# A change to a kernel

A Trainium2 kernel in raw Bass. Each change is traced through the code before it is run; then its result is given, and at the end why.

## The inputs

From the reference program:

~~~python
kernel_name = 'mk_flamingo_gated_d1_seqx_r4_28e059'
~~~

The reference program's inputs, by name, type and shape:

~~~text
x: float32 [16, 256, 512]
ctx_2048: float32 [16, 256, 512]
g_xattn: float32 [1]
g_ffn: float32 [1]
L0_xattn_time_decay: float32 [512]
L0_xattn_time_first: float32 [512]
L0_ffn_router: float32 [512, 8]
L0_ffn_w_up_gate: float32 [8, 512, 704]
L0_ffn_w_down: float32 [8, 352, 512]
L0_ffn_shared_w_up_gate: float32 [512, 2816]
L0_ffn_shared_w_down: float32 [1408, 512]
~~~

## The kernel

This version passes the check below. Parts that the changes do not touch are left out, as marked.

~~~python
from contextlib import ExitStack
import concourse.bass as bass
from concourse import mybir
F32, F16, U32 = mybir.dt.float32, mybir.dt.float16, mybir.dt.uint32
ALU, ACT, AX = mybir.AluOpType, mybir.ActivationFunctionType, mybir.AxisListType
P = 128
BATCH, STEPS, D = 16, 256, 512
KT = D // P
TILES = BATCH * STEPS // P
GT = 4
GROUPS = TILES // GT
NTOK = TILES * P
SEG = P + 1
E, TOPK, I, J = 8, 2, 352, 1408
# ... lines 15 to 19 left out
IM = [min(P, I - P * m) for m in range(IT)]
JT = J // P
EPS = 1e-5
WS = 2.0 ** 7
HS = 2.0 ** 4
TRASH = E * CAP
SLOTS = JT + GT
WCH = 2 * KT + IT
# ... lines 28 to 33 stand in the diff
    with es:
        def sb(name, shape, dt):
            return es.enter_context(nc.sbuf_tensor(name, shape, dt))
        def pb(name, shape):
            return es.enter_context(nc.psum_tensor(name, shape, F32))
        def sem(name):
            return es.enter_context(nc.semaphore(name))
        xln_d = nc.dram_tensor("xln_d", (NTOK, D), F32, kind="Internal").ap()
        slot_out_d = nc.dram_tensor("slot_out_d", (E * CAP, D), F32, kind="Internal").ap()
        slot_tok_d = nc.dram_tensor("slot_tok_d", (TRASH + TOPK * NTOK, 1), F32, kind="Internal").ap()
        acc = sb("acc", [P, TILES * D], F32)
        wreg = sb("wreg", [P, JT * 3 * 1024], F16)
        hreg = sb("hreg", [P, JT * 2 * 512], F16)
# ... lines 47 to 49 left out
        sU = wreg[:, 0:JT * 2048].rearrange("p (m g h k c) -> p m g h k c", m=JT, g=2, h=2, k=KT)
        sD = wreg[:, JT * 2048:JT * 3072].rearrange("p (j h c) -> p j h c", j=JT, h=2)
        hh = hreg[:, :].rearrange("p (j h t) -> p j h t", j=JT, h=2)
# ... lines 53 to 59 left out
        ctxb = [carve(D) for _ in range(2)]
        kbuf = carve(D)
        ek = carve(D)
        xln = [carve(D) for _ in range(2)]
        scan_in = carve(2 * KT * SEG).rearrange("p (n k s) -> p n k s", n=2, k=KT)
        scan_out = carve(2 * KT * SEG).rearrange("p (n k s) -> p n k s", n=2, k=KT)
        nd = carve(2 * D).rearrange("p (n k t) -> p n k t", n=2, k=KT)
# ... lines 67 to 73 left out
        wst = [carve(D) for _ in range(2)]
# ... lines 75 to 87 left out
        rowid = sb("rowid", [P, TILES], F32)
# ... lines 89 to 100 left out
        topv = sb("topv", [P, TILES * 2], F32)
        topi = sb("topi", [P, TILES * 2], F32)
        wcomb = sb("wcomb", [P, TOPK, TILES], F32)
        cslot = sb("cslot", [P, TILES * 2], U32)
# ... lines 105 to 117 left out
        valid = sb("valid", [P, 2, TILES], F32)
        wtmp = sb("wtmp", [P, 2, TILES], F32)
# ... lines 120 to 123 left out
        PT = pb("PT", [P, 512])
# ... lines 125 to 130 left out
        bn1 = sem("bn1"); var1 = sem("var1"); rstd1 = sem("rstd1")
        k_norm = sem("k_norm"); k_turned = sem("k_turned"); v_turned = sem("v_turned"); v_used = sem("v_used")
        ek_ready = sem("ek_ready"); k1_ready = sem("k1_ready"); k2_ready = sem("k2_ready")
        kv_steps = sem("kv_steps"); nd_ready = sem("nd_ready")
        carried = sem("carried"); scanned = sem("scanned"); summed = sem("summed")
        rcp_done = sem("rcp_done"); y_done = sem("y_done"); y_turned = sem("y_turned"); x2_done = sem("x2_done")
        bn2 = sem("bn2"); var2 = sem("var2"); rstd2 = sem("rstd2"); xln_ready = sem("xln_ready")
        xln_stored = [sem(f"xln_stored{r}") for r in range(2)]
        x_turned = sem("x_turned"); xhi_ready = sem("xhi_ready"); xlo_ready = sem("xlo_ready")
        logits_ready = sem("logits_ready"); logits_taken = sem("logits_taken"); top_steps = sem("top_steps")
        wu_in = [sem(f"wu_in{r}") for r in range(4)]
        wd_in = [sem(f"wd_in{r}") for r in range(3)]
        wu_hi = sem("wu_hi"); wu_lo = sem("wu_lo"); wd_hi = sem("wd_hi"); wd_sc = sem("wd_sc"); wd_lo = sem("wd_lo")
# ... lines 144 to 146 left out
        rsteps = sem("rsteps"); pos_ready = sem("pos_ready"); wsteps = sem("wsteps"); tr_steps = sem("tr_steps")
# ... lines 148 to 156 left out
        edown_ready = sem("edown_ready"); ostaged = sem("ostaged")
        ostored = [sem(f"ostored{r}") for r in range(2)]
        cidx_copied = sem("cidx_copied")
        crows = [sem(f"crows{r}") for r in range(4)]
        cfirst = sem("cfirst"); combined = sem("combined"); out_stored = sem("out_stored")
        def acc_tile(c):
            return acc[:, bass.ds(c * D, D)]
        block = es.enter_context(nc.Block())
# ... lines 165 to 174 stand in the diff
                sp.dma_start(acc_tile(c), x_rows[bass.ds(c * P, P), :]).then_inc(in_loaded[r], 16)
                sp.dma_start(ctxb[r], ctx_rows[bass.ds(c * P, P), :]).then_inc(in_loaded[r], 16)
            def attn_group(g, last=False):
                for k in range(GT):
                    c = GT * g + k
                    sp.wait_ge(v_turned, c + 1)
                    if not (last and k >= GT - 2):
                        load_tile(c + 2, k % 2)
                    sp.wait_ge(xln_ready, c + 1)
                    sp.dma_start(xln_d[bass.ds(c * P, P), :], xln[k % 2]).then_inc(xln_stored[k % 2], 16)
# ... lines 185 to 188 left out
            with sp.Fori(0, GROUPS - 1) as n:
                attn_group(n)
            attn_group(GROUPS - 1, last=True)
            sp.wait_ge(slots_sent, 16 * TOPK * TILES)
            sp.dma_start(tokt, slot_tok_d[0:E * CAP, :].rearrange("(a b) o -> a (b o)", b=P)).then_inc(slots_back, 16)
            def load_chunk(e, p, q):
                w = WCH * e + q
                r = (p + q) % 2
                if isinstance(e, int) and w < 2:
                    sp.wait_ge(xlo_ready, TILES)
# ... lines 199 to 212 left out
            with sp.Fori(1, E // 2) as i:
# ... lines 214 to 216 left out
            with sp.Fori(0, GROUPS) as n:
# ... lines 218 to 220 left out
            sp.wait_ge(out_stored, 16 * GROUPS)
            for r in range(2):
                sp.wait_ge(ostored[r], 16 * (E * EC + 1))
                sp.wait_ge(xln_stored[r], 16 * TILES // 2)
            sp.wait_ge(slots_sent, 16 * TOPK * TILES)
        @block.gpsimd
        def _(pool):
# ... lines 228 to 241 left out
            chain(pool.iota(rowid[:, :], pattern=[[P, TILES]], base=0, channel_multiplier=1,
# ... lines 243 to 250 left out
            def wait_alone(s, v):
                pool.wait_ge(s, v)
                pool.sem_inc(pool_waits, 1)
            def inv_std(n, done_v, done_r, c):
                pool.wait_ge(done_v, c + 1)
                pool.tensor_tensor(rstd[:, n:n + 1], ve[:, n:n + 1], mhalf[:, :], ALU.pow).then_inc(done_r, 1)
            def factors(c, k, first):
                ekv = ek.rearrange("p (k t) -> p k t", k=KT)
                pool.wait_ge(ek_ready, c + 1)
                if not (first and k == 0):
                    pool.wait_ge(scanned, c)
                pool.tensor_tensor(scan_in[:, 1, :, 1:SEG], ekv, e12[:, 0, :].unsqueeze(2).to_broadcast([P, KT, P]),
                                   ALU.mult).then_inc(k1_ready, 1)
                if not (first and k == 0):
                    pool.wait_ge(y_done, c)
                pool.tensor_tensor(nd[:, 1], ekv, e12[:, 1, :].unsqueeze(2).to_broadcast([P, KT, P]),
                                   ALU.mult).then_inc(k2_ready, 1)
            def add_states(c):
                pool.wait_ge(nd_ready, c + 1)
                pool.wait_ge(scanned, c + 1)
                pool.tensor_tensor(nd, nd, scan_out[:, :, :, 0:P], ALU.add).then_inc(summed, 1)
            def send_slots(g, t):
                for k in range(TOPK):
                    pool.indirect_dma_start(
                        out=slot_tok_d, out_offset=bass.IndirectOffsetOnAxis(ap=sidx[:, 2 * t + k:2 * t + k + 1], axis=0),
                        in_=stok[:, t:t + 1], in_offset=None).then_inc(slots_sent, 16)
# ... lines 277 to 303 stand in the diff
            pool.wait_ge(gidx_ready, 1)
            pool.wait_ge(hlo_ready, JT * (GROUPS - 1))
            for r in range(2):
                pool.wait_ge(xln_stored[r], 16 * TILES // 2)
            def gather_expert(e, p, first):
                pool.tensor_copy(eidx[:, p, :], gidx[:, bass.ds(ET * e, ET)]).then_inc(eidx_ready, 1)
                wait_alone(eidx_ready, e + 1)
                for s in range(ET):
# ... lines 312 to 318 left out
            with pool.Fori(1, E // 2) as i:
# ... lines 320 to 333 left out
            with pool.Fori(1, GROUPS) as n:
# ... lines 335 to 338 left out
        def _(act):
# ... lines 340 to 344 left out
            ug_v = s_ug.rearrange("(k p) (g m c) -> p g m k c", p=P, g=2, m=JT)
# ... lines 346 to 363 left out
            def split_down_hi(m):
# ... lines 365 to 368 left out
                if m >= 1 and m + 2 < JT:
                    act.wait_ge(wd_lo, m)
                    load_d(m + 2)
            def split_up_hi(m):
                act.wait_ge(wu_in[m % 4], 32 * (m // 4 + 1))
                act.activation(sU[:, m, :, 0], sst_u[:, m % 4], ACT.Copy, scale=WS).then_inc(wu_hi, 1)
                if m >= 1 and m + 3 < JT:
                    act.wait_ge(wu_lo, m)
                    load_u(m + 3)
# ... lines 378 to 384 stand in the diff
                act.wait_ge(x_turned, c + 1)
                act.activation(xT[:, par, 0, :, k * P:(k + 1) * P], PT[:, :].rearrange("p (k t) -> p k t", k=KT),
                               ACT.Copy).then_inc(xhi_ready, 1)
            def shared_hidden(g, gpar, m):
                n = JT * g + m
                r = (gpar + m) % 2
                act.wait_ge(up_ready, n + 1)
                if m >= 2:
                    act.wait_ge(hlo_ready, n - 1)
# ... lines 394 to 418 stand in the diff
                w = WCH * e + q
                r = (p + q) % 2
                act.wait_ge(ew_in[r], 16 * (WCH * half + (WCH * p + q) // 2 + 1))
                if q < 2 * KT:
                    act.activation(eU[p][:, q % 2, 0, q // 2], wst[r][:, 0:I], ACT.Copy, scale=WS).then_inc(ew_hi, 1)
                else:
                    j = q - 2 * KT
                    act.activation(eD[p][0:IM[j], j, 0], wst[r][0:IM[j], :], ACT.Copy, scale=WS).then_inc(ew_hi, 1)
            def gather_hi(e, p, j):
                cc = EC * e + j
                for t in range(2):
                    act.wait_ge(xg_turned, 2 * cc + t + 1)
                    if not (isinstance(e, int) and cc < 2):
                        act.wait_ge(eup_ready, IT * (cc - 1))
                    T = (PT, PR)[t]
                    act.activation(xgT[:, (p + j) % 2, 0, :, t * P:(t + 1) * P],
                                   T[:, :].rearrange("p (k t) -> p k t", k=KT), ACT.Copy).then_inc(xg_hi, 1)
            def expert_hidden(e, p, j, m):
# ... lines 437 to 441 left out
                if not (isinstance(e, int) and n < 2):
# ... lines 443 to 455 left out
            def expert(e, p, half, last=False):
                for j in range(EC):
                    for m in range(IT):
                        q = IT * j + m
                        if not last and q < WCH:
# ... lines 461 to 463 left out
                        elif not last:
# ... lines 465 to 467 left out
                    elif not last:
# ... lines 469 to 472 left out
            act.wait_ge(down_added, TILES - GT)
# ... lines 474 to 477 left out
            with act.Fori(0, E // 2 - 1) as i:
                expert(2 * i, 0, i)
                expert(2 * i + 1, 1, i)
            expert(E - 2, 0, E // 2 - 1)
            expert(E - 1, 1, E // 2 - 1, last=True)
            group(GROUPS - 1, None, 1)
        @block.tensor
        def _(pe):
            def turn(dst, src):
# ... lines 487 to 575 stand in the diff
            pe.wait_ge(rlo, 1)
# ... lines 577 to 587 stand in the diff
                    s = 2 * j + t
                    pe.wait_ge(gathered[t], 16 * cc + 16)
                    if not isinstance(e, int) or cc > 0:
                        pe.wait_ge(xg_lo, 2 * cc)
                    T = (PT, PR)[t]
                    for kt in range(KT):
                        mm = pe.transpose(T[:, kt * P:(kt + 1) * P], xg[s % 2][:, kt * P:(kt + 1) * P], ident[:, :])
                    mm.then_inc(xg_turned, 1)
            def up_chunk(e, p, j):
# ... lines 597 to 600 left out
                for m in range(IT):
# ... lines 602 to 604 left out
                    if not (isinstance(e, int) and n < 2):
# ... lines 606 to 626 left out
            def expert(e, p, last=False):
                for j in range(EC):
                    if j + 1 < EC:
                        up_chunk(e, p, j + 1)
                    elif not last:
# ... lines 632 to 634 left out
                    elif not last:
# ... lines 636 to 638 left out
            pe.wait_ge(rsteps, R_PER * GROUPS)
            pe.transpose(PR[:, 0:E * ET], tokt, ident[0:E * ET, 0:E * ET]).then_inc(slots_turned, 1)
            pe.wait_ge(gidx_ready, 1)
            pe.wait_ge(down_added, TILES - GT)
# ... lines 643 to 645 left out
            with pe.Fori(0, E // 2 - 1) as i:
# ... lines 647 to 649 left out
            expert(E - 1, 1, last=True)
            pe.wait_ge(ostaged, ET * E)
            pe.wait_ge(ehlo_ready, IT * EC * E)
            group(GROUPS - 1, None, 1)
        @block.vector
        def _(dve):
# ... lines 656 to 662 left out
            dve.tensor_scalar(e12[:, 0, :], PR[:, 0:KT], 0.0, -1.0, ALU.max, ALU.mult).then_inc(consts, 1)
# ... lines 664 to 668 left out
            tab_step(dve.tensor_scalar(gates[:, 0:1], gates[:, 3:4], 1.0 / (WS * HS), None, ALU.mult))
            dve.wait_ge(rhi, 1)
            dve.scalar_tensor_tensor(out=rt_w[:, 1], in0=rt_f[:, :, :], scalar=WS, in1=rt_w[:, 0],
                                     op0=ALU.mult, op1=ALU.subtract).then_inc(rlo, 1)
# ... lines 673 to 675 left out
            def wait_alone(s, v):
                dve.wait_ge(s, v)
                dve.sem_inc(dve_waits, 1)
# ... lines 679 to 684 left out
            def stage_a(g, k):
                wait_alone(in_loaded[k % 2], 32 * (2 * g + k // 2 + 1))
                stats(GT * g + k, 0, bn1, var1)
            def stage_b(c, k, first):
                dve.wait_ge(rstd1, c + 1)
                if not (first and k == 0):
                    dve.wait_ge(k_turned, c)
                dve.tensor_scalar(kbuf, acc_tile(c), mv[:, 0, 0:1], rstd[:, 0:1], ALU.subtract, ALU.mult).then_inc(k_norm, 1)
            def stage_g(c, k, first):
                start = k % 2 == 0
                v = PR[:, :].rearrange("p (k t) -> p k t", k=KT)
                if start:
                    dve.memset(scan_in[:, :, :, 0], 0.0).then_inc(carried, 1)
                else:
                    dve.wait_ge(scanned, c)
                    dve.tensor_copy(scan_in[:, :, :, 0], scan_out[:, :, :, P]).then_inc(carried, 1)
                dve.wait_ge(v_turned, c + 1)
                dve.wait_ge(k1_ready, c + 1)
                dve.tensor_tensor(scan_in[:, 0, :, 1:SEG], v, scan_in[:, 1, :, 1:SEG], ALU.mult).then_inc(kv_steps, 1)
                dve.wait_ge(k2_ready, c + 1)
                if not (first and k == 0):
                    dve.wait_ge(y_turned, c)
                dve.tensor_tensor(nd[:, 0], v, nd[:, 1], ALU.mult).then_inc(kv_steps, 1)
                dve.wait_ge(carried, c + 1)
                dve.wait_ge(kv_steps, 2 * c + 2)
                if not (first and k == 0):
                    dve.wait_ge(summed, c)
                if start:
                    dve.tensor_copy(nd[:, 0, :, 0], v[:, :, 0]).then_inc(v_used, 1)
                    dve.memset(nd[:, 1, :, 0], 1.0).then_inc(nd_ready, 1)
                else:
                    dve.sem_inc(v_used, 1)
                    dve.sem_inc(nd_ready, 1)
                for n in range(2):
                    ins = dve.tensor_tensor_scan(scan_out[:, n].rearrange("p k s -> p (k s)"),
                                                 decay.rearrange("p k s -> p (k s)"),
                                                 scan_in[:, n].rearrange("p k s -> p (k s)"), 0.0, ALU.mult, ALU.add)
# ... lines 722 to 730 stand in the diff
                                         op0=ALU.mult, op1=ALU.add).then_inc(x2_done, 1)
                wait_alone(x2_done, c + 1)
                stats(c, 1, bn2, var2)
            def stage_e(g, k, first):
                c = GT * g + k
                dve.wait_ge(rstd2, c + 1)
                if not (first and k < 2):
                    dve.wait_ge(xln_stored[k % 2], 16 * (2 * g + k // 2))
                    dve.wait_ge(x_turned, c - 1)
                dve.tensor_scalar(xln[k % 2], acc_tile(c), mv[:, 1, 0:1], rstd[:, 1:2],
                                  ALU.subtract, ALU.mult).then_inc(xln_ready, 1)
            def stage_f(c, k, par):
                dve.wait_ge(xhi_ready, c + 1)
                dve.tensor_tensor(xT[:, par, 1, :, k * P:(k + 1) * P], PT[:, :].rearrange("p (k t) -> p k t", k=KT),
                                  xT[:, par, 0, :, k * P:(k + 1) * P], ALU.subtract).then_inc(xlo_ready, 1)
            def stage_r(c):
                dve.wait_ge(logits_ready, c + 1)
                dve.tensor_reduce(lt[:, :], PR[:, 0:2 * E].rearrange("p (n e) -> p e n", n=2), AX.X, ALU.add).then_inc(logits_taken, 1)
                wait_alone(logits_taken, c + 1)
                dve.max(top8[:, :], lt[:, :]).then_inc(top_steps, 1)
                wait_alone(top_steps, 4 * c + 1)
                dve.max_index(top8i[:, :], top8[:, :], lt[:, :]).then_inc(top_steps, 1)
                dve.wait_ge(top_steps, 4 * c + 2)
                dve.tensor_copy(topv[:, bass.ds(2 * c, 2)], top8[:, 0:2]).then_inc(top_steps, 1)
                dve.tensor_copy(topi[:, bass.ds(2 * c, 2)], top8i[:, 0:2]).then_inc(top_steps, 1)
            def split_up_lo(m):
                dve.wait_ge(wu_hi, m + 1)
                dve.scalar_tensor_tensor(out=sU[:, m, :, 1], in0=sst_u[:, m % 4], scalar=WS, in1=sU[:, m, :, 0],
                                         op0=ALU.mult, op1=ALU.subtract).then_inc(wu_lo, 1)
            def shared_hidden(g, gpar, m):
                n = JT * g + m
                r = (gpar + m) % 2
# ... lines 763 to 768 stand in the diff
                n = GT * g + t
                dve.wait_ge(down_ready, n + 1)
                dve.scalar_tensor_tensor(out=acc_tile(n), in0=PD[t % 2][:, :], scalar=gates[:, 0:1], in1=acc_tile(n),
                                         op0=ALU.mult, op1=ALU.add).then_inc(down_added, 1)
            def step(g, n, ins):
                ins.then_inc(rsteps, 1)
                wait_alone(rsteps, R_PER * g + n)
            def route_choices(g):
                wait_alone(top_steps, 4 * GT * (g + 1))
                for k in range(TOPK):
                    step(g, 1 + k, dve.tensor_tensor(
                        oh[:, k], topi[:, bass.ds(2 * GT * g, 2 * GT)].rearrange("p (t n) -> p n t", n=2)[:, k].unsqueeze(2)
                        .to_broadcast([P, GT, E]), iotae[:, :].unsqueeze(1).to_broadcast([P, GT, E]), ALU.is_equal))
                step(g, 3, dve.tensor_tensor(ohs[:, :, :], oh[:, 0], oh[:, 1], ALU.add))
                dve.tensor_tensor(ohx[:, 1], ohx[:, 0], ohs[:, 0], ALU.add).then_inc(rsteps, 1)
                dve.wait_ge(rsteps, R_PER * g + 4)
                dve.tensor_tensor(ohx[:, 2], ohx[:, 1], ohs[:, 1], ALU.add).then_inc(rsteps, 1)
                dve.wait_ge(rsteps, R_PER * g + 5)
                dve.tensor_tensor(ohx[:, 3], ohx[:, 2], ohs[:, 2], ALU.add).then_inc(rsteps, 1)
                dve.wait_ge(rsteps, R_PER * g + 6)
            def route_slots(g, first):
                wait_alone(pos_ready, g + 1)
                step(g, 7, dve.tensor_copy(pos[:, :, :], PR[:, 0:GT * E].rearrange("p (t e) -> p t e", e=E)))
                step(g, 8, dve.tensor_tensor(ohx[:, 0], ohx[:, 3], ohs[:, 3], ALU.add))
                for k in range(TOPK):
                    step(g, 9 + k, dve.tensor_tensor(sprod[:, k], oh[:, k], pos[:, :, :], ALU.mult))
                step(g, 11, dve.tensor_reduce(posk[:, :, :], sprod[:, :, :, :], AX.X, ALU.add))
                vg = valid[:, :, bass.ds(GT * g, GT)]
                tg = topi[:, bass.ds(2 * GT * g, 2 * GT)].rearrange("p (t n) -> p n t", n=2)
                step(g, 12, dve.tensor_scalar(vg, posk[:, :, :], float(CAP), None, ALU.is_lt))
                step(g, 13, dve.tensor_scalar(posk[:, :, :], posk[:, :, :], float(CAP - 1), None, ALU.min))
                step(g, 14, dve.scalar_tensor_tensor(out=slot[:, :, :], in0=tg, scalar=float(CAP), in1=posk[:, :, :],
                                                     op0=ALU.mult, op1=ALU.add))
                step(g, 15, dve.tensor_copy(cslot[:, bass.ds(2 * GT * g, 2 * GT)].rearrange("p (t n) -> p n t", n=2),
                                            slot[:, :, :]))
                if not first:
                    wait_alone(slots_sent, 16 * TOPK * GT * g)
                step(g, 16, dve.tensor_copy(stok[:, :], rowid[:, bass.ds(GT * g, GT)]))
                for k in range(TOPK):
                    dve.tensor_scalar(trash[:, k], stok[:, :], float(TRASH + NTOK * k), None, ALU.add).then_inc(tr_steps, 1)
                wait_alone(tr_steps, 5 * g + 2)
                dve.tensor_tensor(slot[:, :, :], slot[:, :, :], trash[:, :, :], ALU.subtract).then_inc(tr_steps, 1)
                wait_alone(tr_steps, 5 * g + 3)
                dve.tensor_tensor(slot[:, :, :], slot[:, :, :], vg, ALU.mult).then_inc(tr_steps, 1)
                wait_alone(tr_steps, 5 * g + 4)
# ... lines 814 to 843 stand in the diff
                        if s < JT:
# ... lines 845 to 859 stand in the diff
                ins.then_inc(wsteps, 1)
                dve.wait_ge(wsteps, nw[0])
            tv = topv[:, :].rearrange("p (t n) -> p n t", n=2)
            wstep(dve.tensor_tensor(wtmp[:, 0], tv[:, 1], tv[:, 0], ALU.subtract))
            wstep(dve.tensor_scalar(wtmp[:, 0], wtmp[:, 0], 1.0 / WS, None, ALU.mult))
            dve.wait_ge(exps, 5)
            wstep(dve.tensor_scalar(wtmp[:, 0], wtmp[:, 1], 1.0, None, ALU.add))
            wstep(dve.reciprocal(wcomb[:, 0, :], wtmp[:, 0]))
            wstep(dve.tensor_tensor(wcomb[:, 1, :], wcomb[:, 0, :], wtmp[:, 1], ALU.mult))
            wstep(dve.scalar_tensor_tensor(out=wcomb[:, :, :], in0=wcomb[:, :, :], scalar=gates[:, 3:4],
                                           in1=valid[:, :, :], op0=ALU.mult, op1=ALU.mult))
            def weights_lo(e, p, q):
# ... lines 872 to 874 left out
                if q < 2 * KT:
                    dve.scalar_tensor_tensor(out=eU[p][:, q % 2, 1, q // 2], in0=wst[r][:, 0:I], scalar=WS,
                                             in1=eU[p][:, q % 2, 0, q // 2], op0=ALU.mult, op1=ALU.subtract).then_inc(ew_lo, 1)
                else:
                    j = q - 2 * KT
                    dve.scalar_tensor_tensor(out=eD[p][0:IM[j], j, 1], in0=wst[r][0:IM[j], :], scalar=WS,
                                             in1=eD[p][0:IM[j], j, 0], op0=ALU.mult, op1=ALU.subtract).then_inc(ew_lo, 1)
            def gather_lo(e, p, j):
                for t in range(2):
                    dve.wait_ge(xg_hi, 2 * (EC * e + j) + t + 1)
                    T = (PT, PR)[t]
# ... lines 886 to 888 left out
            def expert_hidden(e, p, j, m):
# ... lines 890 to 893 left out
                dve.scalar_tensor_tensor(out=esr[r][0:M, :], in0=PU[r][1][0:M, 0:CH], scalar=HS / WS,
                                         in1=esr[r][0:M, :], op0=ALU.mult, op1=ALU.mult).then_inc(eh_ready, 1)
# ... lines 896 to 898 left out
            def expert(e, p, last=False):
                for j in range(EC):
                    for m in range(IT):
                        q = IT * j + m
                        if not last and q < WCH:
# ... lines 904 to 906 left out
                        elif not last:
# ... lines 908 to 910 left out
                    elif not last:
# ... lines 912 to 920 left out
            with dve.Fori(0, E // 2 - 1) as i:
# ... lines 922 to 924 left out
            expert(E - 1, 1, last=True)
            def combine(n, t):
                c = GT * n + t
                dve.wait_ge(crows[t], 32 * (n + 1))
                dve.scalar_tensor_tensor(out=acc_tile(c), in0=cg[t][:, 0, :], scalar=wcomb[:, 0, bass.ds(c, 1)],
                                         in1=acc_tile(c), op0=ALU.mult, op1=ALU.add).then_inc(cfirst, 1)
                dve.wait_ge(cfirst, c + 1)
# ... lines 932 to 937 stand in the diff
                    shared_hidden(GROUPS - 1, 1, s)
                else:
                    add_down(GROUPS - 1, s - JT)
            for t in range(GT):
                combine(GROUPS - 1, t)
_INS = ["x", "ctx_2048", "g_xattn", "g_ffn", "L0_xattn_time_decay", "L0_xattn_time_first", "L0_ffn_router",
        "L0_ffn_w_up_gate", "L0_ffn_w_down", "L0_ffn_shared_w_up_gate", "L0_ffn_shared_w_down"]
def kernel(**inputs):
# ... lines 946 to 950 left out
    for name in _INS:
        a = np.ascontiguousarray(inputs[name])
        arrays[f"in_{name}"] = a
        args.append(nc.dram_tensor(f"in_{name}", a.shape, mybir.dt.from_np(a.dtype), kind="ExternalInput").ap())
    args.append(nc.dram_tensor("out_0", (BATCH, STEPS, D), F32, kind="ExternalOutput").ap())
    build(nc, *args)
    return run(nc, [arrays], core_ids=[0]).results[0]["out_0"]
~~~

## The check

Each version is built for the chip and then run in the instruction-level simulator with its race detector on. The run must end, and the outputs must be finite and agree with the reference within bounds. A version can fail by a data race, a semaphore race, a deadlock, NaN or inf, wrong values, a read of memory that it has not written, or a refusal by the build. The simulator fills memory that was never written with NaN and refuses most reads of bytes that still belong to an earlier tile. The race detector takes semaphore waits and drains, with what follows from them, as order. Queue order serves between TensorE's matmuls and transposes, except in the row-tile case below; on another engine it does not order a compute instruction's write after an earlier compute instruction's read, whatever the distance. It also counts as data races, when nothing orders them, two engines on one PSUM bank and 32-partition quadrant, reads included; two matmuls from different row tiles of one tiling mode into one bank and quadrant; and two Pool instructions in which different Q7 cores both read or both write the same 16 partitions, the cores being counted from each operand's start partition. A wait on an engine's compute instruction covers its earlier compute instructions. Most reads of SBUF or PSUM bytes last written under another tensor's name are refused, padding included.

## Change 1, to the kernel above

~~~diff
--- before.py
+++ after.py
@@ -28,6 +28,7 @@
 TABS = 6
 SPLIT_FIRST = 6
 PMADE = 9
+MID, LATE = 14, 18
 R_PREF, R_PER = 6, 17
 def build(nc, x, ctx_in, g_x, g_f, t_decay, t_first, router, w_ug, w_dn, s_ug, s_dn, out):
     es = ExitStack()
@@ -165,10 +166,13 @@
         x_rows, ctx_rows, out_rows = (t.rearrange("b t d -> (b t) d") for t in (x, ctx_in, out))
         def ups_at(gs, step):
             if gs is None:
-                return [step // 2] if step % 2 == 0 and step // 2 < SPLIT_FIRST else []
+                return [step // 2] if step >= 0 and step % 2 == 0 and step // 2 < SPLIT_FIRST else []
             return [step + SPLIT_FIRST] if isinstance(gs, int) and gs == 0 and step + SPLIT_FIRST < JT else []
-        def tiles_at(first, step):
-            return [k for k in range(GT) if first + 3 * k == step]
+        def tiles_at(stage, step, last=False):
+            return ([k for k in range(GT) if 3 * (k - 1) + stage == step] +
+                    [GT for _ in range(1) if SLOTS - 3 + stage == step and not last])
+        def steps_of(first):
+            return range(-5 if first else 0, SLOTS)
         @block.sync
         def _(sp):
             def load_tile(c, r):
@@ -277,27 +281,30 @@
             def split_down_lo(m):
                 pool.wait_ge(wd_hi, m + 1)
                 pool.tensor_tensor(sD[:, m, 1], sst_d[:, m % 3], sD[:, m, 0], ALU.subtract).then_inc(wd_lo, 1)
-            def attn_group(g, first=False, route=True):
-                for s in range(SLOTS):
-                    for k in tiles_at(3, s):
+            def attn_group(g, first=False, last=False):
+                for s in steps_of(first):
+                    for k in tiles_at(-2, s, last):
+                        inv_std(0, var1, rstd1, GT * g + k)
+                    for k in tiles_at(4, s):
                         inv_std(1, var2, rstd2, GT * g + k)
-                    for k in tiles_at(0, s):
-                        inv_std(0, var1, rstd1, GT * g + k)
-                    for k in tiles_at(1, s):
+                    for k in tiles_at(0, s, last):
                         factors(GT * g + k, k, first)
+                    for k in tiles_at(2, s, last):
                         add_states(GT * g + k)
-                    if first and s < JT:
+                    if first and 0 <= s < JT:
                         split_down_lo(s)
-                    if route:
-                        for t in tiles_at(5, s):
-                            if t == 0:
-                                wait_alone(rsteps, R_PER * g)
-                            send_slots(g - 1, t)
-            attn_group(0, first=True, route=False)
+                    if not first and s >= SLOTS - 2:
+                        if s == SLOTS - 2:
+                            wait_alone(rsteps, R_PER * g)
+                        for t in range(2):
+                            send_slots(g - 1, 2 * (s - SLOTS + 2) + t)
+            attn_group(0, first=True)
             attn_group(1)
-            with pool.Fori(1, GROUPS // 2) as n:
+            with pool.Fori(1, GROUPS // 2 - 1) as n:
                 attn_group(2 * n)
                 attn_group(2 * n + 1)
+            attn_group(GROUPS - 2)
+            attn_group(GROUPS - 1, last=True)
             pool.wait_ge(rsteps, R_PER * GROUPS)
             for t in range(GT):
                 send_slots(GROUPS - 1, t)
@@ -378,7 +385,7 @@
             def exp_k(c, k, first):
                 act.wait_ge(k_turned, c + 1)
                 if not (first and k == 0):
-                    act.wait_ge(y_done, c)
+                    act.wait_ge(k2_ready, c)
                 act.activation(ek, PT[:, :], ACT.Exp).then_inc(ek_ready, 1)
             def x_hi(g, k, first, par):
                 c = GT * g + k
@@ -394,25 +401,27 @@
                 act.activation(srng[:, r, :], PU[r][0][:, :], ACT.Silu, scale=1.0 / WS).then_inc(silu_done, 1)
                 act.wait_ge(h_ready, n + 1)
                 act.activation(hh[:, m, 0, :], srng[:, r, :], ACT.Copy).then_inc(hhi_ready, 1)
-            def group(gs, ga, gpar, first=False):
-                for s in range(SLOTS):
+            def group(gs, ga, gpar, first=False, last=False):
+                for s in steps_of(first):
                     if ga is not None:
-                        for k in tiles_at(1, s):
+                        for k in tiles_at(6, s):
+                            x_hi(ga, k, first, 1 - gpar)
+                        for k in tiles_at(0, s, last):
                             exp_k(GT * ga + k, k, first)
-                        for k in tiles_at(5, s):
-                            x_hi(ga, k, first, 1 - gpar)
                     for m in ups_at(gs, s):
                         split_up_hi(m)
                     if gs is None:
-                        if s < JT:
+                        if 0 <= s < JT:
                             split_down_hi(s)
                     elif s < JT:
                         shared_hidden(gs, gpar, s)
             group(None, 0, 1, first=True)
             group(0, 1, 0)
-            with act.Fori(0, GROUPS // 2 - 1) as n:
+            with act.Fori(0, GROUPS // 2 - 2) as n:
                 group(2 * n + 1, 2 * n + 2, 1)
                 group(2 * n + 2, 2 * n + 3, 0)
+            group(GROUPS - 3, GROUPS - 2, 1)
+            group(GROUPS - 2, GROUPS - 1, 0, last=True)
             act.wait_ge(wsteps, 2)
             act.activation(wtmp[:, 1], wtmp[:, 0], ACT.Exp).then_inc(exps, 1)
             def weights_hi(e, p, q, half):
@@ -487,89 +496,109 @@
                 for kt in range(KT):
                     mm = pe.transpose(dst[:, kt * P:(kt + 1) * P], src[:, kt * P:(kt + 1) * P], ident[:, :])
                 return mm
-            def turn_kv(g, k, first, route):
-                c = GT * g + k
+            def turn_k(c, k, first):
                 pe.wait_ge(k_norm, c + 1)
-                if not (first and k == 0):
-                    pe.wait_ge(x2_done, c)
+                if k == 1:
+                    pe.wait_ge(ek_ready, c)
+                elif not (first and k == 0):
+                    pe.wait_ge(xlo_ready, c if k == GT else c - 1)
                 turn(PT, kbuf).then_inc(k_turned, 1)
-                if k == 1 and route:
-                    pe.wait_ge(rsteps, R_PER * (g - 1) + R_PREF + 1)
-                if not (first and k < 2):
-                    pe.wait_ge(logits_taken, c if k == 0 else c - 1)
+            def turn_v(c, k, first):
+                if k == 1:
+                    pe.wait_ge(v_used, c)
+                elif not (first and k == 0):
+                    pe.wait_ge(logits_taken, c if k == GT else c - 1)
                 turn(PR, ctxb[k % 2]).then_inc(v_turned, 1)
-            def turn_y(c):
+            def turn_y(c, k):
                 pe.wait_ge(y_done, c + 1)
-                if not (isinstance(c, int) and c == 0):
+                if k < GT - 1:
+                    pe.wait_ge(ek_ready, c + 2)
+                else:
                     pe.wait_ge(xlo_ready, c)
                 turn(PT, nd[:, 0].rearrange("p k t -> p (k t)")).then_inc(y_turned, 1)
             def turn_x(c, k):
                 pe.wait_ge(xln_ready, c + 1)
+                turn(PT, xln[k % 2]).then_inc(x_turned, 1)
+            def logits(g, k, par, route):
+                c = GT * g + k
+                pe.wait_ge(xlo_ready, c + 1)
                 if k < GT - 1:
-                    pe.wait_ge(ek_ready, c + 2)
-                turn(PT, xln[k % 2]).then_inc(x_turned, 1)
-            def logits(c, k, par):
-                pe.wait_ge(xlo_ready, c + 1)
-                pe.wait_ge(v_used, c + 2 if k < GT - 1 else c + 1)
+                    pe.wait_ge(v_used, c + 2)
+                elif route:
+                    pe.wait_ge(rsteps, R_PER * (g - 1) + R_PREF + 1)
+                else:
+                    pe.wait_ge(logits_taken, c)
                 for hl in range(2):
                     for kt in range(KT):
                         mm = pe.matmul(PR[:, 0:2 * E], xT[:, par, hl, kt, k * P:(k + 1) * P], rt_w[:, :, kt, :],
                                        start=(hl == 0 and kt == 0), stop=(hl == 1 and kt == KT - 1))
                 mm.then_inc(logits_ready, 1)
-            def positions(g, turned):
+            def positions(g, taken):
                 pe.wait_ge(rsteps, R_PER * g + R_PREF)
-                if turned is not None:
-                    pe.wait_ge(v_used, turned)
+                pe.wait_ge(logits_taken, taken)
                 pe.matmul(PR[:, 0:GT * E], pref[:, 0, :], ohs[:, :, :], start=True, stop=False)
                 pe.matmul(PR[:, 0:GT * E], pref[:, 1, :], ohx[:, 0:GT, :], start=False, stop=True).then_inc(pos_ready, 1)
-            def up_pair(g, gpar, m, split):
+            def up_pair(g, gpar, m, split, turns):
                 n = JT * g + m
                 r = (gpar + m) % 2
                 if split:
                     pe.wait_ge(wu_lo, m + 1)
                 if m >= 2:
                     pe.wait_ge(h_ready, n - 1)
+                done = 0
                 for gu in range(2):
                     for kt in range(KT):
                         for a, b in ((0, 0), (0, 1), (1, 0)):
+                            for turned in turns.get(done, ()):
+                                turned()
                             mm = pe.matmul(PU[r][gu][:, :], sU[:, m, gu, a, kt, :], xT[:, gpar, b, kt, :],
                                            start=(kt == 0 and a + b == 0), stop=(kt == KT - 1 and a == 1))
+                            done += 1
                 mm.then_inc(up_ready, 1)
-            def down_tile(g, t):
+            def down_tile(g, t, turns):
                 n = GT * g + t
                 if t >= 2:
                     pe.wait_ge(down_added, n - 1)
+                done = 0
                 for j in range(JT):
                     if t == 0:
                         pe.wait_ge(hlo_ready, JT * g + j + 1)
                     for a, b in ((0, 0), (0, 1), (1, 0)):
+                        for turned in turns.get(done, ()):
+                            turned()
                         mm = pe.matmul(PD[t % 2][:, :], hh[:, j, a, t * P:(t + 1) * P], sD[:, j, b, :],
                                        start=(j == 0 and a + b == 0), stop=(j == JT - 1 and a == 1))
+                        done += 1
                 mm.then_inc(down_ready, 1)
-            def group(gs, ga, gpar, first=False, split=False):
+            def group(gs, ga, gpar, first=False, split=False, last=False):
                 if gs is not None:
                     pe.wait_ge(xlo_ready, GT * gs + GT)
-                for s in range(SLOTS):
+                for s in steps_of(first):
+                    turns = {0: [], MID: [], LATE: []}
                     if ga is not None:
-                        for k in tiles_at(3, s):
-                            turn_y(GT * ga + k)
-                        for k in tiles_at(1, s):
-                            turn_kv(ga, k, first, not first)
-                        for k in tiles_at(5, s):
-                            turn_x(GT * ga + k, k)
                         for k in tiles_at(6, s):
-                            logits(GT * ga + k, k, 1 - gpar)
-                        if s == 2 and not first:
-                            positions(ga - 1, GT * ga + 1)
-                    if gs is not None:
-                        if s < JT:
-                            up_pair(gs, gpar, s, split)
-                        else:
-                            if split and s == JT:
-                                pe.wait_ge(wd_lo, JT)
-                            down_tile(gs, s - JT)
-                if ga is not None:
-                    logits(GT * ga + GT - 1, GT - 1, 1 - gpar)
+                            turns[0].append(lambda k=k: turn_x(GT * ga + k, k))
+                        for k in tiles_at(7, s):
+                            turns[0].append(lambda k=k: logits(ga, k, 1 - gpar, not first))
+                        for k in tiles_at(2, s, last):
+                            turns[0].append(lambda k=k: turn_v(GT * ga + k, k, first))
+                        for k in tiles_at(4, s):
+                            turns[MID].append(lambda k=k: turn_y(GT * ga + k, k))
+                        for k in tiles_at(0, s, last):
+                            turns[LATE].append(lambda k=k: turn_k(GT * ga + k, k, first))
+                        if s == SLOTS - 3 and not first:
+                            turns[0].append(lambda: positions(ga - 1, GT * ga + 3))
+                        if s == SLOTS - 1 and last:
+                            turns[LATE].append(lambda: positions(ga, TILES))
+                    if gs is None:
+                        for turned in turns[0] + turns[MID] + turns[LATE]:
+                            turned()
+                    elif s < JT:
+                        up_pair(gs, gpar, s, split, turns)
+                    else:
+                        if split and s == JT:
+                            pe.wait_ge(wd_lo, JT)
+                        down_tile(gs, s - JT, turns)
             pe.wait_ge(pmade, PMADE)
             pe.wait_ge(tab_in, 32)
             pe.transpose(PR[:, 0:2 * KT], tab_rows, ident[0:2 * KT, 0:2 * KT]).then_inc(tab_turned, 1)
@@ -577,11 +606,11 @@
             pe.wait_ge(tabs, TABS)
             group(None, 0, 1, first=True)
             group(0, 1, 0, split=True)
-            with pe.Fori(0, GROUPS // 2 - 1) as n:
+            with pe.Fori(0, GROUPS // 2 - 2) as n:
                 group(2 * n + 1, 2 * n + 2, 1)
                 group(2 * n + 2, 2 * n + 3, 0)
-            pe.wait_ge(logits_taken, TILES)
-            positions(GROUPS - 1, None)
+            group(GROUPS - 3, GROUPS - 2, 1)
+            group(GROUPS - 2, GROUPS - 1, 0, last=True)
             def turn_slots(e, p, j):
                 cc = EC * e + j
                 for t in range(2):
@@ -722,9 +751,9 @@
                 ins.then_inc(scanned, 1)
             def stage_d(c):
                 wait_alone(summed, c + 1)
-                dve.reciprocal(ek, nd[:, 1].rearrange("p k t -> p (k t)")).then_inc(rcp_done, 1)
+                dve.reciprocal(nd[:, 1], nd[:, 1]).then_inc(rcp_done, 1)
                 dve.wait_ge(rcp_done, c + 1)
-                dve.tensor_tensor(nd[:, 0], nd[:, 0], ek.rearrange("p (k t) -> p k t", k=KT), ALU.mult).then_inc(y_done, 1)
+                dve.tensor_tensor(nd[:, 0], nd[:, 0], nd[:, 1], ALU.mult).then_inc(y_done, 1)
             def stage_x(c):
                 dve.wait_ge(y_turned, c + 1)
                 dve.scalar_tensor_tensor(out=acc_tile(c), in0=PT[:, :], scalar=gates[:, 2:3], in1=acc_tile(c),
@@ -763,6 +792,9 @@
                 dve.wait_ge(silu_done, n + 1)
                 dve.scalar_tensor_tensor(out=srng[:, r, :], in0=PU[r][1][:, :], scalar=HS / WS, in1=srng[:, r, :],
                                          op0=ALU.mult, op1=ALU.mult).then_inc(h_ready, 1)
+            def shared_hidden_lo(g, gpar, m):
+                n = JT * g + m
+                r = (gpar + m) % 2
                 dve.wait_ge(hhi_ready, n + 1)
                 dve.tensor_tensor(hh[:, m, 1, :], srng[:, r, :], hh[:, m, 0, :], ALU.subtract).then_inc(hlo_ready, 1)
             def add_down(g, t):
@@ -814,30 +846,34 @@
                 dve.tensor_tensor(slot[:, :, :], slot[:, :, :], trash[:, :, :], ALU.add).then_inc(tr_steps, 1)
                 wait_alone(tr_steps, 5 * g + 5)
                 step(g, 17, dve.tensor_copy(sidx[:, :].rearrange("p (t n) -> p n t", n=2), slot[:, :, :]))
-            def group(gs, ga, gpar, first=False):
+            def group(gs, ga, gpar, first=False, last=False):
                 par = 1 - gpar
-                for s in range(SLOTS):
-                    if ga is not None:
-                        for k in tiles_at(3, s):
-                            stage_x(GT * ga + k)
-                        for k in tiles_at(0, s):
-                            stage_a(ga, k)
-                        for k in tiles_at(4, s):
-                            stage_e(ga, k, first)
-                        for k in tiles_at(5, s):
-                            stage_f(GT * ga + k, k, par)
-                        for k in tiles_at(6, s):
-                            stage_r(GT * ga + k)
-                        for k in tiles_at(0, s):
-                            stage_b(GT * ga + k, k, first)
-                        for k in tiles_at(1, s):
-                            stage_g(GT * ga + k, k, first)
-                        for k in tiles_at(2, s):
-                            stage_d(GT * ga + k)
-                        if s == 0 and not first:
-                            route_choices(ga - 1)
-                        if s == 3 and not first:
-                            route_slots(ga - 1, isinstance(ga, int) and ga == 1)
+                for s in steps_of(first):
+                    for k in tiles_at(7, s):
+                        stage_r(GT * ga + k)
+                    for k in tiles_at(6, s):
+                        stage_f(GT * ga + k, k, par)
+                    for k in tiles_at(5, s):
+                        stage_e(ga, k, first)
+                    if gs is not None and 1 <= s <= JT:
+                        shared_hidden_lo(gs, gpar, s - 1)
+                    for k in tiles_at(3, s, last):
+                        stage_d(GT * ga + k)
+                    for k in tiles_at(-2, s, last):
+                        stage_a(ga, k)
+                    for k in tiles_at(4, s):
+                        stage_x(GT * ga + k)
+                    for k in tiles_at(-2, s, last):
+                        stage_b(GT * ga + k, k, first)
+                    for k in tiles_at(2, s, last):
+                        stage_g(GT * ga + k, k, first)
+                    if s == SLOTS - 4 and not first:
+                        route_choices(ga - 1)
+                    if s == SLOTS - 3 and not first:
+                        route_slots(ga - 1, isinstance(ga, int) and ga == 1)
+                    if s == SLOTS - 1 and last:
+                        route_choices(ga)
+                        route_slots(ga, False)
                     for m in ups_at(gs, s):
                         split_up_lo(m)
                     if gs is not None:
@@ -845,15 +881,13 @@
                             shared_hidden(gs, gpar, s)
                         else:
                             add_down(gs, s - JT)
-                if ga is not None:
-                    stage_r(GT * ga + GT - 1)
             group(None, 0, 1, first=True)
             group(0, 1, 0)
-            with dve.Fori(0, GROUPS // 2 - 1) as n:
+            with dve.Fori(0, GROUPS // 2 - 2) as n:
                 group(2 * n + 1, 2 * n + 2, 1)
                 group(2 * n + 2, 2 * n + 3, 0)
-            route_choices(GROUPS - 1)
-            route_slots(GROUPS - 1, False)
+            group(GROUPS - 3, GROUPS - 2, 1)
+            group(GROUPS - 2, GROUPS - 1, 0, last=True)
             nw = [0]
             def wstep(ins):
                 nw[0] += 1
@@ -932,6 +966,8 @@
                 dve.scalar_tensor_tensor(out=acc_tile(c), in0=cg[t][:, 1, :], scalar=wcomb[:, 1, bass.ds(c, 1)],
                                          in1=acc_tile(c), op0=ALU.mult, op1=ALU.add).then_inc(combined, 1)
             for s in range(SLOTS):
+                if 1 <= s <= JT:
+                    shared_hidden_lo(GROUPS - 1, 1, s - 1)
                 for c in range(2 * s, min(2 * s + 2, TILES - GT)):
                     combine(c // GT, c % GT)
                 if s < JT:
~~~

### Trace

1. The hunks in order.
 - Constants: `MID, LATE = 14, 18`. `ups_at` guards negative steps, `tiles_at` gets a new formula with an entry for `GT`, and `steps_of` is new.
 - Pool `attn_group`: new stages, slot sends at the last two steps, and peeled last groups.
 - ACT: `exp_k` waits on `k2_ready`. `group` uses stages 6 and 0.
 - PE: `turn_kv` is split into `turn_k` (PT) and `turn_v` (PR). `turn_y`, `logits` and `positions` have new waits. `turns` are woven into `up_pair` and `down_tile`.
 - DVE: `stage_d` takes the reciprocal in place in `nd[:, 1]`. `shared_hidden_lo` is split off, `group` has new stages, and the final loop calls `shared_hidden_lo`.

2. Constants. JT = 1408 / 128 = 11, GT = 4 and SLOTS = 15. TILES = 16 * 256 / 128 = 32, so GROUPS = 8. `steps_of(True)` is -5..14 and `steps_of(False)` is 0..14.

3. `tiles_at` by hand. `3 * (k - 1) + stage == step` puts k = 0, 1, 2, 3 at stage-3, stage, stage+3, stage+6. `SLOTS - 3 + stage == step` puts `GT` (the next group's tile 0) at stage+12.
 - Stage 0: -3, 0, 3, 6, and 12 for GT.
 - Stage 2: -1, 2, 5, 8, and 14 for GT.
 - Stage 3: 0, 3, 6, 9; GT would be 15, out of range, and k = 0 falls at step 0 of its own group. Consistent.
 - Stages 4 to 7: every k from 0 to 3 lies between 1 and 13.
 - Stage -2: -5, -2, 1, 4, and 10 for GT.

4. Does each tile get stage -2 exactly once? Group 0 has `first=True` and visits -5, -2, 1, 4, so tiles 0 to 3 are served, and step 10 serves tile 4. Group 1 visits only 0..14: step 1 gives k = 2 (tile 6), step 4 gives k = 3 (tile 7), step 10 gives tile 8. Tile 5 (k = 1) would need step -2, which is step 13 of group 0. The second list yields only `GT`, and only at step 10. So tile 5 has no stage -2 on any engine. The same holds for tiles 9, 13, 17, 21, 25 and 29.

5. What hangs on stage -2? DVE runs `stage_a` and `stage_b` there, and Pool runs `inv_std(0, ...)`. `stage_b` is where `k_norm` is incremented. After group 0, tiles 0 to 4 have contributed, so `k_norm` is 5.

6. Who needs more? PE in `group(0, 1, 0, split=True)`, step 0: `tiles_at(0, 0)` is [1], so `turn_k(5, 1, False)` sits at LATE = 18 and runs before the 19th matmul of `up_pair(0, 0, 0, ...)`. That pair has 2 * 4 * 3 = 24 matmuls, so key 18 is reached. It begins `pe.wait_ge(k_norm, c + 1)`, that is 6.

7. Could a later `stage_b` give the sixth increment? Tile 6's `stage_b` is at DVE step 1. At step 0, DVE first does `stage_d(4)` (its `add_states` ran at Pool step 14, stage 2), and then reaches `shared_hidden(0, 0, 0)`, which has `dve.wait_ge(silu_done, n + 1)` = 1. `silu_done` comes from ACT's `shared_hidden`, after `act.wait_ge(up_ready, n + 1)`. `up_ready` is incremented by the last matmul of the pair that PE is blocked inside. ACT itself stops earlier, at `exp_k(5)`: `act.wait_ge(k_turned, c + 1)` = 6. So DVE never reaches step 1.

8. Even past that point, `stage_b(6)` needs `rstd1 >= 7` while tile 5 contributed nothing to `rstd1`. The counts cannot recover.

9. Can something in group 0 fail before this? PT order is turn_k(0) at -3, turn_k(1) at 0, turn_y(0) at 1, turn_x(0) at 3, turn_k(2) at 3.
 - turn_k(1) waits `ek_ready` 1, so the exp has read PT.
 - turn_y(0) waits `ek_ready` 2.
 - turn_x(0) waits `xln_ready` 1, which DVE raises after `stage_x(0)` read PT.
 - turn_k(2) waits `xlo_ready` 1.
 - turn_y(3) at 10 waits `xlo_ready` 3, and turn_k(4) at 12 waits 4, after turn_x(3).
 The bank is handed over each time.

10. PR in group 0: turn_v(1) at 2 waits `v_used` 1, logits(0) at 4 waits 2, turn_v(2) at 5 waits `logits_taken` 1. logits(3) at 13 waits `logits_taken` 3, and turn_v(4) at 14 waits 4. `v_used` is raised only after `kv_steps >= 2 * c + 2`, so both earlier PR reads are done. Each hand-over has its wait.

11. `ek`: `exp_k` overwrites it after `k2_ready >= c`, whose increment follows both Pool reads of the previous tile, and `stage_d` no longer touches `ek`. `nd[:, 1]`: the in-place reciprocal waits `summed`, the product waits `rcp_done`, and Pool's next write waits `y_done`. `kbuf`: `stage_b(1)` waits `k_turned` 1.

12. Early `stage_a(1)` now follows `stage_b(0)` closely on DVE, and `stage_b(0)` reads `mv`. The body of `stats` is left out. `rstd[:, 0]` is rewritten by Pool only after `var1` 2, a later DVE increment that covers `stage_b(0)`. No fault shows in the printed lines.

13. Does the prologue itself progress? Tile 0 passes stages -2, 0, 2, 3, 4 at -5, -3, -1, 0, 1, and the loads of tiles 2 and 3 follow `v_turned` 1 and 2. Tile 4's `stage_a` at step 10 needs its load, released by `v_turned` 3 at step 5. No cycle appears there.

14. Weighing. The missing k = 1 entry at stage -2 is certain on every schedule: PE waits for `k_norm` 6 with the count at 5, ACT waits for `k_turned` 6, and DVE waits for `silu_done` 1. Group 0 shows no earlier race in the printed lines. The forecast is a hang at the start of the second group.

Verdict before the run: it deadlocks (chance of passing: 3 in 100).

### Result

The version deadlocked.

~~~text
DeadlockException: Deadlock detected!
simulate(): machine quiescent with 8 timeline(s) still parked — deadlock:
  Core 0: ACT waits for PE, PE waits for DVE, DVE waits for ACT.
  The program has branches, so an instruction said to be still to come may never run.
  Core 0: ACT is stuck at I-1491 (EventSemaphore, just before kernel.py:389): k_turned (Sem117) is 5 and must be >= 6. PE I-3313 (Matmult, kernel.py:497) would add 1, but comes 4 instructions after I-3309, where PE is stuck; 18 more instructions would add to it.
  Core 0: PE is stuck at I-3309 (EventSemaphore, just before kernel.py:497): k_norm (Sem116) is 5 and must be >= 6. DVE I-9258 (TensorScalarPtr, kernel.py:721) would add 1, but comes 15 instructions after I-9233, where DVE is stuck; 13 more instructions would add to it.
  Core 0: DVE is stuck at I-9233 (TensorScalarPtr, kernel.py:787): wu_hi (Sem151) is 6 and must be >= 7. ACT I-1494 (Activation, kernel.py:381) would add 1, but comes 2 instructions after I-1491, where ACT is stuck; 4 more instructions would add to it.
  Core 0: SP is stuck at I-12324 (FusedRegOps, just before kernel.py:188): xln_ready (Sem135) is 4 and must be >= 5. DVE I-9266 (TensorScalarPtr, kernel.py:769) would add 1, but comes 19 instructions after I-9233, where DVE is stuck; 19 more instructions would add to it.
  Core 0: PL is stuck at I-543 (EventSemaphore, just before kernel.py:266): ek_ready (Sem120) is 5 and must be >= 6. ACT I-1492 (Activation, kernel.py:389) would add 1, but comes 1 instruction after I
~~~

## Trying a fix

Step 4 found it: `tiles_at` never yields `GT + 1`, so tile 5 has no stage -2. The message's PE line shows `k_norm` 5 where 6 is needed, its ACT line `k_turned` 5 of 6. The PL line is cut after its counts.

~~~diff
--- before.py
+++ after.py
@@ -171,5 +171,5 @@
         def tiles_at(stage, step, last=False):
             return ([k for k in range(GT) if 3 * (k - 1) + stage == step] +
-                    [GT for _ in range(1) if SLOTS - 3 + stage == step and not last])
+                    [GT + i for i in range(2) if SLOTS - 3 + 3 * i + stage == step and not last])
         def steps_of(first):
             return range(-5 if first else 0, SLOTS)
~~~

At stage -2, `GT + 1` now falls at step 13, so every tile is served once on DVE and Pool. At stages 0, 2 and 3 it would fall at 15, 17 and 18, outside the group. Tile 5 is loaded after `v_turned` 4, and `k_turned` 5 comes at step 12, so step 13 can proceed. The risk is a later race in steady groups, which the hang hid; the hand-over waits printed for PT and PR seem complete. Chance of passing: 90 in 100.

The patched version passed the check.

The passing run confirms the cause and bears out the forecast; the patched version was not run on a chip. The patch cures the fault: `GT + 1` gives the skipped tiles their stage -2 at step 13, two steps before step 0 of the next group. It adds no wait beyond those inside the stages that it issues, and gives up no part of the change.

## Why change 1 failed

A `wait_ge` whose count needs an increment that is never issued cannot end. That rule follows from the code. The Trainium skill's page on debugging hangs names unsatisfiable semaphore waits as a cause of hangs, so a chip would hang too (not run).

Before the change, the stages began at step 0 or later, and `tiles_at(0, s)` put all four tiles at 0, 3, 6 and 9 of their own group. No tile depended on the preceding group for an early stage.

The trace in hindsight. The forecast was right, by the real cause. Step 4 decided it, and steps 5 and 6 give the count against the wait.

Step 7 is false in "and then reaches `shared_hidden(0, 0, 0)`". `ups_at(0, 0)` is [6], so `split_up_lo(6)` comes first, and DVE stops there with `wu_hi` 6 against 7. Step 14 repeats it in "DVE waits for `silu_done` 1"; the right value is `wu_hi` 7. The ring still closes through ACT.

The message settles step 13: the prologue progresses, since `k_turned` and `ek_ready` reach 5. Step 12 rested on the left-out body of `stats`; the patched version's pass shows no fault there.

To carry over. When a software pipeline is re-staged with negative stages, list for a non-first group every tile whose step falls below 0 and check that the preceding group issues each one, not only the next tile 0.
